# A change to a kernel

A Trainium2 kernel in Tile. Each change is traced through the code before it is run; then its result is given, and at the end why.

## The inputs

From the reference program:

~~~python
kernel_name = 'mk_prb_d1_jaxref_r8_2b400a'
_drawn_inputs = setup_inputs
def setup_inputs(seed: int=0):
    np.random.seed(seed)
    _w = jnp.asarray
    def _L0_attn_setup():
        import jax, jax.numpy as jnp
        import numpy as np
        B, S, D, H, F = (4, 1024, 128, 16, 64)
        DK = D // H
        EPS = 1e-06
        def _heads(x, W, b):
            y = jnp.einsum('bsd,de->bse', x, W) + b
            return y.reshape(x.shape[0], x.shape[1], H, DK).transpose(0, 2, 1, 3)
        key = jax.random.key(seed)
        ks = jax.random.split(key, 6)
        scale = 1.0 / np.sqrt(D)
        x = jax.random.normal(ks[0], (B, S, D), dtype=jnp.float32)
        Wq = jax.random.normal(ks[1], (D, D), dtype=jnp.float32) * scale
        Wk = jax.random.normal(ks[2], (D, D), dtype=jnp.float32) * scale
        Wv = jax.random.normal(ks[3], (D, D), dtype=jnp.float32) * scale
        Wo = jax.random.normal(ks[4], (D, D), dtype=jnp.float32) * scale
        rw = jax.random.normal(ks[5], (H, DK, F), dtype=jnp.float32) / np.sqrt(DK)
        zb = jnp.zeros((D,), dtype=jnp.float32)
        return {'x': x, 'Wq': Wq, 'bq': zb, 'Wk': Wk, 'bk': zb, 'Wv': Wv, 'bv': zb, 'Wo': Wo, 'bo': zb, 'rw': rw}
    _L0_attn_in = _L0_attn_setup()
    def _L0_ffn_setup():
        import jax, jax.numpy as jnp
        import numpy as np
        E, H, I = (8, 128, 512)
        B, S = (4, 256)
        key = jax.random.key(seed)
        k0, k1, k2, k3 = jax.random.split(key, 4)
        s = 0.02
        return {'hidden_states': jax.random.normal(k0, (B, S, H), dtype=jnp.float32), 'w1': jax.random.normal(k1, (E, H, I), dtype=jnp.float32) * s, 'b1': jnp.zeros((E, I), dtype=jnp.float32), 'w2': jax.random.normal(k2, (E, I, H), dtype=jnp.float32) * s, 'b2': jnp.zeros((E, H), dtype=jnp.float32), 'wr': jax.random.normal(k3, (H, E), dtype=jnp.float32) * s, 'br': jnp.zeros((E,), dtype=jnp.float32)}
    _L0_ffn_in = _L0_ffn_setup()
    _d = {'L0_attn_x': _L0_attn_in['x'], 'L0_attn_Wq': _L0_attn_in['Wq'], 'L0_attn_bq': _L0_attn_in['bq'], 'L0_attn_Wk': _L0_attn_in['Wk'], 'L0_attn_bk': _L0_attn_in['bk'], 'L0_attn_Wv': _L0_attn_in['Wv'], 'L0_attn_bv': _L0_attn_in['bv'], 'L0_attn_Wo': _L0_attn_in['Wo'], 'L0_attn_bo': _L0_attn_in['bo'], 'L0_attn_rw': _L0_attn_in['rw'], 'L0_ffn_w1': _L0_ffn_in['w1'], 'L0_ffn_b1': _L0_ffn_in['b1'], 'L0_ffn_w2': _L0_ffn_in['w2'], 'L0_ffn_b2': _L0_ffn_in['b2'], 'L0_ffn_wr': _L0_ffn_in['wr'], 'L0_ffn_br': _L0_ffn_in['br']}
    _x0 = _d['L0_attn_x']
    _d['L0_attn_x'] = jax.random.normal(jax.random.fold_in(jax.random.key(seed), 1), (16, 256, 128), dtype=_x0.dtype)
    del _x0
    return _d
def setup_inputs(seed=0):
    import zlib
    import numpy as np
    out = dict(_drawn_inputs(seed))
    spreads = {'L0_attn_bq': (0.0, 0.8),
     'L0_attn_bk': (0.0, 0.8),
     'L0_attn_bv': (0.0, 0.1),
     'L0_attn_bo': (0.0, 0.1),
     'L0_ffn_b1': (0.0, 0.636),
     'L0_ffn_b2': (0.0, 0.1),
     'L0_ffn_br': (0.0, 0.1)}
    factors = {}
    for name, (base, spread) in spreads.items():
        noise = np.random.default_rng([zlib.crc32(name.encode()), seed]).standard_normal(out[name].shape)
        drawn = base * np.exp(spread * noise) if base else spread * noise
        out[name] = jnp.asarray(drawn.astype(out[name].dtype))
    for name, factor in factors.items():
        out[name] = (out[name] * factor).astype(out[name].dtype)
    return out
~~~

## The kernel

This version passes the check below.

~~~python
from contextlib import ExitStack
import concourse.bass as bass
import concourse.tile as tile
from concourse import mybir
from concourse._compat import with_exitstack
from concourse.masks import make_identity, make_upper_triangular
F32 = mybir.dt.float32
I32 = mybir.dt.int32
AF = mybir.ActivationFunctionType
ALU = mybir.AluOpType
AX = mybir.AxisListType
PSUM = bass.MemoryType.PSUM
DRAM = bass.MemoryType.DRAM
P = 128
B, S, D = 16, 256, 128
NTOK = B * S
NT = NTOK // P
H, DK, F = 16, 8, 64
HF = H * F
NPAIR = H // 2
Q = 32
KW = P + 1
E, I = 8, 512
NC = I // P
NSLOT = NT + E - 1
W1O, W2O, B1O, B2O = 0, I, 2 * I, 2 * I + NC
WROW = B2O + D
EPS = 1e-6
LN_EPS = 1e-5
CHUNK_B = 4
NCHUNK = B // CHUNK_B
CT = 2 * CHUNK_B
NONE = NTOK
AHEAD = 3
FFN_FROM, FFN_TO = 4, 15
_COLS = {}
_n = 0
for _k, _w in [
    ("wv", D), ("wr", E), ("bv", D), ("br", E), ("bo", D),
    ("wq", D), ("wk", D), ("bq", 1), ("bk", 1), ("rwf", 2 * P), ("wo", D),
]:
    _COLS[_k] = (_n, _n + _w)
    _n += _w
CW = _n
CW0 = _COLS["bo"][1]
@with_exitstack
def attn_plus_top1_moe(ctx: ExitStack, tc: tile.TileContext, x, cpack, wpack, out):
    nc = tc.nc
    const = ctx.enter_context(tc.tile_pool(name="const", bufs=1))
    route = ctx.enter_context(tc.tile_pool(name="route", bufs=1))
    wpool = ctx.enter_context(tc.tile_pool(name="wpool", bufs=AHEAD + 2))
    xpool = ctx.enter_context(tc.tile_pool(name="xpool", bufs=AHEAD + 2))
    norm = ctx.enter_context(tc.tile_pool(name="norm", bufs=4))
    xnp = ctx.enter_context(tc.tile_pool(name="xnp", bufs=2))
    work = ctx.enter_context(tc.tile_pool(name="work", bufs=2))
    work3 = ctx.enter_context(tc.tile_pool(name="work3", bufs=3))
    dram = ctx.enter_context(tc.tile_pool(name="dram", bufs=1, space=DRAM))
    ps_f = ctx.enter_context(tc.tile_pool(name="ps_f", bufs=4, space=PSUM))
    ps_sm = ctx.enter_context(tc.tile_pool(name="ps_sm", bufs=3, space=PSUM))
    ps_h = ctx.enter_context(tc.tile_pool(name="ps_h", bufs=1, space=PSUM))
    x_v = x.rearrange("b (p j) d -> p b j d", j=2)
    out_v = out.rearrange("b (p j) d -> p b j d", j=2)
    xc = []
    for c in range(NCHUNK):
        t = const.tile([P, CHUNK_B, 2, D], F32, name=f"x_{c}")
        step = 2 if c == 0 else CHUNK_B
        for i in range(0, CHUNK_B, step):
            b0 = c * CHUNK_B + i
            nc.sync.dma_start(out=t[:, i : i + step], in_=x_v[:, b0 : b0 + step])
        xc.append(t)
    cw0 = const.tile([P, CW0], F32, name="cw0")
    nc.scalar.dma_start(out=cw0, in_=cpack[:, :CW0])
    cw1 = const.tile([P, CW - CW0], F32, name="cw1")
    nc.scalar.dma_start(out=cw1, in_=cpack[:, CW0:])
    def cst(k):
        a, z = _COLS[k]
        return cw0[:, a:z] if z <= CW0 else cw1[:, a - CW0 : z - CW0]
    wvr = cw0[:, : D + E]
    bv_bc, br_bc, bo_bc = cst("bv"), cst("br"), cst("bo")
    ident = const.tile([P, P], F32, name="ident")
    make_identity(nc, ident)
    tri = const.tile([P, P], F32, name="tri")
    make_upper_triangular(nc, tri, val=1.0, diag=True)
    ones = const.tile([P, P], F32, name="ones")
    nc.gpsimd.memset(ones, 1.0)
    zeros = const.tile([1, P], F32, name="zeros")
    nc.vector.memset(zeros, 0.0)
    iota_i = const.tile([P, P], I32, name="iota_i")
    nc.gpsimd.iota(iota_i, pattern=[[1, P]], base=0, channel_multiplier=0)
    iota_f = const.tile([P, P], F32, name="iota_f")
    nc.vector.tensor_copy(iota_f, iota_i)
    pid_i = const.tile([P, 1], I32, name="pid_i")
    nc.gpsimd.iota(pid_i, pattern=[[1, 1]], base=0, channel_multiplier=1)
    pid_f = const.tile([P, 1], F32, name="pid_f")
    nc.vector.tensor_copy(pid_f, pid_i)
    tok_i = const.tile([P, NT], I32, name="tok_i")
    nc.gpsimd.iota(tok_i, pattern=[[S, B], [1, 2]], base=-NONE, channel_multiplier=2)
    tok_f = const.tile([P, NT], F32, name="tok_f")
    nc.vector.tensor_copy(tok_f, tok_i)
    slot_i = const.tile([P, NSLOT], I32, name="slot_i")
    nc.gpsimd.iota(slot_i, pattern=[[P, NSLOT]], base=0, channel_multiplier=1)
    slot_f = const.tile([P, NSLOT], F32, name="slot_f")
    nc.vector.tensor_copy(slot_f, slot_i)
    hid_i = const.tile([P, 1], I32, name="hid_i")
    nc.vector.tensor_scalar(hid_i, pid_i, 3, 1, ALU.logical_shift_right, ALU.bitwise_and)
    hid_f = const.tile([P, 1], F32, name="hid_f")
    nc.vector.tensor_copy(hid_f, hid_i)
    hmask = const.tile([P, P], F32, name="hmask")
    nc.vector.tensor_scalar(hmask[:, :F], hid_f.to_broadcast([P, F]), 0.0, None, ALU.is_equal)
    nc.vector.tensor_scalar(hmask[:, F:], hid_f.to_broadcast([P, F]), 1.0, None, ALU.is_equal)
    xd = dram.tile([NTOK + 1, D], F32, name="xd")
    yd = dram.tile([NTOK + NSLOT * P, D], F32, name="yd")
    xd_v = xd[:NTOK].rearrange("(b p j) d -> p b j d", p=P, j=2)
    yd_v = yd[:NTOK].rearrange("(b p j) d -> p b j d", p=P, j=2)
    kps = []
    for i in range(2):
        t = const.tile([P, 2, NPAIR, KW], F32, name=f"kp_{i}")
        nc.gpsimd.memset(t[:, :, :, P:], EPS)
        kps.append(t)
    xnT, vaug = [], []
    lg = route.tile([P, NT, E], F32, name="lg")
    nc.sync.dma_start(out=xd[NTOK:], in_=zeros)
    def layernorm(c):
        xf = xc[c].rearrange("p b j d -> p (b j) d")
        st = norm.tile([P, CHUNK_B, 6], F32, name="st")
        for i in range(CHUNK_B):
            nc.vector.bn_stats(st[:, i, :], xc[c][:, i].rearrange("p j d -> p d j"))
        st3 = st.rearrange("p b (j s) -> p (b j) s", s=3)
        var = norm.tile([P, CT], F32, name="var")
        nc.vector.tensor_scalar(var, st3[:, :, 2], 1.0 / D, LN_EPS, ALU.mult, ALU.add)
        sd = norm.tile([P, CT], F32, name="sd")
        nc.scalar.activation(sd, var, AF.Sqrt)
        rs = norm.tile([P, CT], F32, name="rs")
        nc.vector.reciprocal(rs, sd)
        nc.vector.tensor_mul(rs, rs, var)
        nc.vector.tensor_add(sd, sd, rs)
        nc.vector.tensor_scalar_mul(sd, sd, 0.5)
        rstd = norm.tile([P, CT], F32, name="rstd")
        nc.vector.reciprocal(rstd, sd)
        nmr = norm.tile([P, CT], F32, name="nmr")
        nc.vector.scalar_tensor_tensor(nmr, st3[:, :, 1], -1.0, rstd, ALU.mult, ALU.mult)
        xn_c = xnp.tile([P, CT, D], F32, tag="xn", name="xn")
        xnT_c = xnp.tile([P, CT, P], F32, tag="xnT", name="xnT", bufs=3)
        va_c = const.tile([P, CT, NPAIR, Q], F32, name=f"va_{c}")
        nc.gpsimd.memset(va_c[:, :, :, Q // 2 :], 1.0)
        for i in range(CT):
            nc.scalar.activation(
                xn_c[:, i, :], xf[:, i, :], AF.Identity, bias=nmr[:, i : i + 1], scale=rstd[:, i : i + 1]
            )
        nc.sync.dma_start(
            out=xd_v[:, c * CHUNK_B : (c + 1) * CHUNK_B], in_=xn_c.rearrange("p (b j) d -> p b j d", j=2)
        )
        for g in range(CT // 4):
            pt = ps_sm.tile([P, 4, P], F32, tag="sm", name="pt")
            for i in range(4):
                nc.tensor.transpose(pt[:, i, :], xn_c[:, 4 * g + i, :], ident)
            nc.scalar.copy(xnT_c[:, 4 * g : 4 * g + 4, :], pt)
        for g in range(CT // 2):
            pv = ps_f.tile([P, 2, D + E], F32, tag="f", name="pv")
            for i in range(2):
                nc.tensor.matmul(pv[:, i, :], xnT_c[:, 2 * g + i, :], wvr, start=True, stop=True)
            i0 = c * CT + 2 * g
            nc.vector.tensor_add(
                lg[:, i0 : i0 + 2, :], pv[:, :, D:], br_bc.unsqueeze(1).to_broadcast([P, 2, E])
            )
            nc.vector.tensor_add(
                va_c[:, 2 * g : 2 * g + 2, :, : Q // 2],
                pv[:, :, :D].rearrange("p t (h d) -> p t h d", d=Q // 2),
                bv_bc.rearrange("p (h d) -> p h d", d=Q // 2).unsqueeze(1).to_broadcast([P, 2, NPAIR, Q // 2]),
            )
        xnT.append(xnT_c)
        vaug.append(va_c)
    rt = {}
    def routing():
        def bc_e(a):
            return a.unsqueeze(2).to_broadcast([P, NT, E])
        m1 = route.tile([P, NT], F32, name="m1")
        nc.vector.tensor_reduce(m1, lg, AX.X, ALU.max)
        oh = route.tile([P, NT, E], F32, name="oh")
        nc.vector.tensor_tensor(oh, lg, bc_e(m1), ALU.is_equal)
        rank = route.tile([P, E], F32, name="rank")
        nc.vector.tensor_scalar(rank, iota_f[:, :E], -1.0, float(E), ALU.mult, ALU.add)
        nc.vector.tensor_mul(oh, oh, rank.unsqueeze(1).to_broadcast([P, NT, E]))
        first = route.tile([P, NT], F32, name="first")
        nc.vector.tensor_reduce(first, oh, AX.X, ALU.max)
        nc.vector.tensor_tensor(oh, oh, bc_e(first), ALU.is_equal)
        ohf = oh.rearrange("p t e -> p (t e)")
        pref_ps = ps_sm.tile([P, NT, E], F32, tag="sm", name="pref_ps")
        nc.tensor.matmul(pref_ps.rearrange("p t e -> p (t e)"), tri, ohf, start=True, stop=True)
        tot_ps = ps_sm.tile([P, NT, E], F32, tag="sm", name="tot_ps")
        nc.tensor.matmul(tot_ps.rearrange("p t e -> p (t e)"), ones, ohf, start=True, stop=True)
        tot = route.tile([P, E, NT], F32, name="tot")
        nc.vector.tensor_copy(tot, tot_ps.rearrange("p t e -> p e t"))
        one_et = route.tile([P, E * NT], F32, name="one_et")
        nc.vector.memset(one_et, 1.0)
        run = route.tile([P, E, NT], F32, name="run")
        nc.vector.tensor_tensor_scan(
            run.rearrange("p e t -> p (e t)"), one_et, tot.rearrange("p e t -> p (e t)"), 0.0, ALU.mult, ALU.add
        )
        cnt = route.tile([P, E], F32, name="cnt")
        nc.vector.tensor_reduce(cnt, tot, AX.X, ALU.add)
        gt = route.tile([P, E, NT], F32, name="gt")
        edge = route.tile([P, NT], F32, name="edge")
        nc.vector.tensor_scalar_mul(edge, iota_f[:, :NT], float(P))
        nc.vector.tensor_tensor(
            gt,
            cnt.unsqueeze(2).to_broadcast([P, E, NT]),
            edge.unsqueeze(1).to_broadcast([P, E, NT]),
            ALU.is_gt,
        )
        ntile = route.tile([P, E], F32, name="ntile")
        nc.vector.tensor_reduce(ntile, gt, AX.X, ALU.add)
        cum = route.tile([P, E], F32, name="cum")
        nc.vector.tensor_tensor_scan(cum, one_et[:, :E], ntile, 0.0, ALU.mult, ALU.add)
        off = route.tile([P, E], F32, name="off")
        nc.vector.tensor_sub(off, cum, ntile)
        nc.vector.tensor_scalar(off, off, float(P), -1.0, ALU.mult, ALU.add)
        nc.vector.tensor_sub(off, off, run[:, :, NT - 1])
        nc.vector.tensor_add(off, off, cnt)
        nc.vector.tensor_sub(run, run, tot)
        nc.vector.tensor_add(run, run, off.unsqueeze(2).to_broadcast([P, E, NT]))
        slot = route.tile([P, NT, E], F32, name="slot")
        nc.vector.tensor_add(slot, pref_ps, run.rearrange("p e t -> p t e"))
        nc.vector.tensor_mul(slot, slot, oh)
        dest_f = route.tile([P, NT], F32, name="dest_f")
        nc.vector.tensor_reduce(dest_f, slot, AX.X, ALU.add)
        dest = route.tile([P, NT], I32, name="dest")
        nc.vector.tensor_copy(dest, dest_f)
        lo_i = route.tile([P, NT], I32, name="lo_i")
        nc.vector.tensor_scalar(lo_i, dest, P - 1, None, ALU.bitwise_and)
        hi_i = route.tile([P, NT], I32, name="hi_i")
        nc.vector.tensor_scalar(hi_i, dest, 7, None, ALU.logical_shift_right)
        lo_f = route.tile([P, NT], F32, name="lo_f")
        nc.vector.tensor_copy(lo_f, lo_i)
        hi_f = route.tile([P, NT], F32, name="hi_f")
        nc.vector.tensor_copy(hi_f, hi_i)
        high = route.tile([P, NT, NSLOT], F32, name="high")
        nc.vector.tensor_tensor(
            high,
            iota_f[:, :NSLOT].unsqueeze(1).to_broadcast([P, NT, NSLOT]),
            hi_f.unsqueeze(2).to_broadcast([P, NT, NSLOT]),
            ALU.is_equal,
        )
        nc.vector.tensor_mul(high, high, tok_f.unsqueeze(2).to_broadcast([P, NT, NSLOT]))
        ps_tok = ps_sm.tile([P, NSLOT], F32, tag="sm", name="ps_tok")
        for g in range(NT // CT):
            tiles = slice(g * CT, (g + 1) * CT)
            low = xnp.tile([P, CT, P], F32, tag="xn", name="low")
            nc.vector.tensor_tensor(
                low,
                iota_f.unsqueeze(1).to_broadcast([P, CT, P]),
                lo_f[:, tiles].unsqueeze(2).to_broadcast([P, CT, P]),
                ALU.is_equal,
            )
            for i in range(g * CT, (g + 1) * CT):
                nc.tensor.matmul(ps_tok, low[:, i % CT, :], high[:, i, :], start=(i == 0), stop=(i == NT - 1))
        token = route.tile([P, NSLOT], I32, name="token")
        routed = nc.vector.tensor_scalar_add(token, ps_tok, float(NONE))
        spare = route.tile([P, NSLOT], F32, name="spare")
        nc.vector.scalar_tensor_tensor(spare, ps_tok, 0.0, slot_f, ALU.is_equal, ALU.mult)
        row = route.tile([P, NSLOT], I32, name="row")
        nc.vector.scalar_tensor_tensor(row, spare, float(NONE), ps_tok, ALU.add, ALU.add)
        le = route.tile([1, NSLOT, E], F32, name="le")
        nc.vector.tensor_tensor(
            le,
            cum[:1].unsqueeze(1).to_broadcast([1, NSLOT, E]),
            iota_f[:1, :NSLOT].unsqueeze(2).to_broadcast([1, NSLOT, E]),
            ALU.is_le,
        )
        exp_f = route.tile([1, NSLOT], F32, name="exp_f")
        nc.vector.tensor_reduce(exp_f, le, AX.X, ALU.add)
        expert = route.tile([1, NSLOT], I32, name="expert")
        nc.vector.tensor_scalar_min(expert, exp_f, float(E - 1))
        lg2 = route.tile([P, NT, E], F32, name="lg2")
        nc.vector.scalar_tensor_tensor(lg2, oh, -3.0e38, lg, ALU.mult, ALU.add)
        gate = route.tile([P, NT], F32, name="gate")
        nc.vector.tensor_reduce(gate, lg2, AX.X, ALU.max)
        nc.vector.tensor_sub(gate, gate, m1)
        nc.scalar.activation(gate, gate, AF.Exp)
        nc.vector.tensor_scalar_add(gate, gate, 1.0)
        nc.vector.reciprocal(gate, gate)
        rt.update(token=token, row=row, expert=expert, gate=gate, routed=routed)
    def after(ins, earlier, why, kind=mybir.DependencyClass.Sync):
        tc.add_manual_dep(
            ins.ins,
            earlier.ins.name,
            mybir.DependencyInfo(kind, mybir.DependencyReason.DATA),
            reason=why,
        )
    proj, feats = {}, {}
    def project(k):
        c, i0 = 4 * k // CT, 4 * k % CT
        rhs = xnT[c][:, i0 : i0 + 4, :].rearrange("p t k -> p (t k)")
        res = []
        for w, bias, name in (("wk", "bk", "kT"), ("wq", "bq", "qT")):
            pp = ps_sm.tile([P, 512], F32, tag="sm", name="pp")
            nc.tensor.matmul(pp, cst(w), rhs, start=True, stop=True)
            t = work.tile([P, 4, P], F32, name=name)
            nc.scalar.activation(t.rearrange("p t k -> p (t k)"), pp, AF.Identity, bias=cst(bias))
            res.append(t)
        proj[k] = res
    def key_features(b):
        kT = proj[b // 2][0]
        kp = kps[b % 2]
        pk = [ps_f.tile([P, 2, 2 * P], F32, tag="f", name="pk") for _ in range(4)]
        for t in range(2):
            for g in range(4):
                rows = slice(Q * g, Q * g + Q)
                nc.tensor.matmul(
                    pk[g][:, t, :], kT[rows, 2 * (b % 2) + t, :], cst("rwf")[rows], start=True, stop=True
                )
        for g in range(4):
            nc.scalar.activation(
                kp[:, :, 2 * g : 2 * g + 2, :P], pk[g].rearrange("p t (j f) -> p t j f", f=P), AF.Relu
            )
    def query_features(k, i):
        qT = proj[k][1].rearrange("p t k -> p (t k)")
        if i == 0:
            feats[k] = work.tile([P, NPAIR, 4 * P], F32, name="qpT")
        pq = [ps_f.tile([P, 512], F32, tag="f", name="pq") for _ in range(4)]
        for u in range(2):
            cols = slice(u * S, (u + 1) * S)
            for g in range(4):
                rows = slice(Q * g, Q * g + Q)
                nc.tensor.matmul(
                    pq[g][:, cols],
                    cst("rwf")[rows, i * P : (i + 1) * P],
                    qT[rows, cols],
                    start=True,
                    stop=True,
                )
        for g in range(4):
            nc.vector.tensor_scalar(feats[k][:, 2 * g + i, :], pq[g], 0.0, EPS, ALU.max, ALU.add)
    state = {}
    def keys_values(b):
        c, bl = b // CHUNK_B, b % CHUNK_B
        kp = kps[b % 2]
        pkv = ps_sm.tile([P, 2, KW], F32, tag="sm", name="pkv")
        for r in range(2):
            for t in range(2):
                for q in range(4):
                    j = 4 * r + q
                    nc.tensor.matmul(
                        pkv[Q * q : Q * q + Q, r, :],
                        vaug[c][:, 2 * bl + t, j, :],
                        kp[:, t, j, :],
                        start=(t == 0),
                        stop=(t == 1),
                    )
        kvm = work.tile([P, 2, P], F32, name="kvm")
        for r in range(2):
            nc.vector.scalar_tensor_tensor(
                kvm[:, r, :], pkv[:, r, :P], pkv[:, r, P:], hmask, ALU.add, ALU.mult
            )
        state[b] = kvm
    def transpose_kv(b):
        kvm = state[b]
        pt = ps_sm.tile([P, 2, P], F32, tag="sm", name="pt_kv")
        for r in range(2):
            nc.tensor.transpose(pt[:, r, :], kvm[:, r, :], ident)
        nd = work.tile([P, 2, 4, Q], F32, name="nd")
        nc.scalar.copy(nd.rearrange("p r q c -> p r (q c)"), pt)
        state[b] = nd
    def attend(b):
        nd = state[b]
        qpT = feats[b // 2]
        cols = slice((b % 2) * S, (b % 2 + 1) * S)
        pa = ps_sm.tile([P, 2, S], F32, tag="sm", name="pa")
        for r in range(2):
            for q in range(4):
                nc.tensor.matmul(
                    pa[Q * q : Q * q + Q, r, :], nd[:, r, q, :], qpT[:, 4 * r + q, cols], start=True, stop=True
                )
        at = work.tile([P, 2, S // Q, 2, 2, DK], F32, name="at")
        nc.vector.transpose(at.rearrange("p r b a h d -> p (r b a h d)"), pa.rearrange("p r s -> p (r s)"))
        den = work.tile([P, 2, S // Q, 2], F32, name="den")
        nc.vector.tensor_scalar_add(den, at[:, :, :, 1, :, 0], EPS)
        nc.vector.reciprocal(den, den)
        att = work.tile([P, S // Q, 2, 2, DK], F32, name="att")
        for r in range(2):
            nc.vector.tensor_mul(
                att[:, :, r], at[:, r, :, 0], den[:, r].unsqueeze(3).to_broadcast([P, S // Q, 2, DK])
            )
        attT = work.tile([P, 2, P], F32, name="attT")
        nc.vector.transpose(attT.rearrange("p t k -> p (t k)"), att.rearrange("p b r h d -> p (b r h d)"))
        state[b] = attT
    def output(b):
        c, bl = b // CHUNK_B, b % CHUNK_B
        attT = state.pop(b)
        pw = ps_sm.tile([P, 2, D], F32, tag="sm", name="pw")
        for t in range(2):
            nc.tensor.matmul(pw[:, t, :], attT[:, t, :], cst("wo"), start=True, stop=True)
        nc.vector.tensor_add(xc[c][:, bl], pw, xc[c][:, bl])
    def add_bias(c):
        xf = xc[c].rearrange("p b j d -> p (b j) d")
        ins = nc.vector.tensor_add(xf, xf, bo_bc.unsqueeze(1).to_broadcast([P, CT, D]))
        after(ins, rt["routed"], "behind the routing", mybir.DependencyClass.NoSync)
    def fetch_y(b0, n):
        yg = work3.tile([P, n, 2, D], F32, name="yg")
        ins = nc.sync.dma_start(out=yg, in_=yd_v[:, b0 : b0 + n])
        for sc in scattered:
            after(ins, sc, "the rows of all tokens are in place")
        for b in range(b0, b0 + n):
            ygs[b] = yg[:, b - b0]
    def combine(b):
        c, bl = b // CHUNK_B, b % CHUNK_B
        res = work3.tile([P, 2, D], F32, name="res")
        for t in range(2):
            i = 2 * b + t
            nc.vector.scalar_tensor_tensor(
                res[:, t, :], ygs[b][:, t, :], rt["gate"][:, i : i + 1], xc[c][:, bl, t, :], ALU.mult, ALU.add
            )
        nc.sync.dma_start(out=out_v[:, b], in_=res)
    fs, ygs, scattered = {}, {}, []
    def ffn_fetch(s):
        xg = xpool.tile([P, D], F32, name="xg")
        nc.gpsimd.indirect_dma_start(
            out=xg,
            out_offset=None,
            in_=xd[:, :],
            in_offset=bass.IndirectOffsetOnAxis(ap=rt["token"][:, s : s + 1], axis=0),
        )
        w = wpool.tile([P, WROW], F32, name="w")
        e = nc.sync.value_load(rt["expert"][:1, s : s + 1], min_val=0, max_val=E - 1)
        nc.sync.dma_start(out=w, in_=wpack[bass.ds(e, 1)].rearrange("e p w -> (e p) w"))
        fs[s] = (w, xg)
    def ffn_in(s):
        w, xg = fs[s]
        pt = ps_sm.tile([P, P], F32, tag="sm", name="pt_x")
        nc.tensor.transpose(pt, xg, ident)
        xT = work3.tile([P, P], F32, name="xT")
        nc.vector.tensor_copy(xT, pt)
        fs[s] = (w, xT)
    def ffn_up(s):
        w, xT = fs[s]
        ph = ps_h.tile([P, NC, P], F32, tag="h", name="ph")
        hT = work3.tile([P, NC, P], F32, name="hT")
        for i in range(NC):
            nc.tensor.matmul(ph[:, i, :], w[:, W1O + i * P : W1O + (i + 1) * P], xT, start=True, stop=True)
        for i in range(NC):
            nc.scalar.activation(hT[:, i, :], ph[:, i, :], AF.Gelu, bias=w[:, B1O + i : B1O + i + 1])
        fs[s] = (w, hT)
    def ffn_down(s):
        w, hT = fs.pop(s)
        py = ps_sm.tile([P, D], F32, tag="sm", name="py")
        for i in range(NC):
            nc.tensor.matmul(
                py, hT[:, i, :], w[:, W2O + i * P : W2O + (i + 1) * P], start=(i == 0), stop=(i == NC - 1)
            )
        y = work3.tile([P, D], F32, name="y")
        nc.vector.tensor_add(y, py, w[:, B2O:])
        ins = nc.gpsimd.indirect_dma_start(
            out=yd[:, :],
            out_offset=bass.IndirectOffsetOnAxis(ap=rt["row"][:, s : s + 1], axis=0),
            in_=y,
            in_offset=None,
        )
        tc.declare_no_dep(ins.ins, group="rows", reason="the rows of other tokens")
        tc.add_to_no_dep_group("rows", ins.ins)
        scattered.append(ins)
    def ffn_step(s):
        if s == 0:
            for i in range(AHEAD):
                yield lambda i=i: ffn_fetch(i)
        if s + AHEAD < NSLOT:
            yield lambda: ffn_fetch(s + AHEAD)
        if s < NSLOT:
            yield lambda: ffn_in(s)
        if 0 <= s - 1 < NSLOT:
            yield lambda: ffn_up(s - 1)
        if 0 <= s - 2 < NSLOT:
            yield lambda: ffn_down(s - 2)
    def attn_step(b):
        k = b // 2
        if b < B:
            yield lambda: key_features(b)
        if 0 <= b - 1 < B:
            yield lambda: keys_values(b - 1)
        if b < B:
            yield lambda: query_features(k, b % 2)
        if 0 <= b - 2 < B:
            yield lambda: attend(b - 2)
        if 0 <= b - 1 < B:
            yield lambda: transpose_kv(b - 1)
        if b in (2, 3, 4, 5):
            yield lambda: add_bias(b - 2)
        if b % 2 == 1 and k + 1 < B // 2:
            yield lambda: project(k + 1)
        if 0 <= b - 3 < B:
            yield lambda: output(b - 3)
    layernorm(0)
    layernorm(1)
    project(0)
    ffn_units = [u for s in range(NSLOT + 2) for u in ffn_step(s)]
    n_ffn = 0
    combined = 0
    for b in range(B + 3):
        if b == 1:
            layernorm(2)
        if b == 2:
            layernorm(3)
            routing()
        units = list(attn_step(b))
        share = 0.0
        if b >= FFN_FROM:
            left = max(1, FFN_TO - b)
            share = (len(ffn_units) - n_ffn) / left / len(units)
        due = 0.0
        for u in units:
            u()
            due += share
            while due >= 1.0 and n_ffn < len(ffn_units):
                ffn_units[n_ffn]()
                n_ffn += 1
                due -= 1.0
        if b >= FFN_TO:
            while n_ffn < len(ffn_units):
                ffn_units[n_ffn]()
                n_ffn += 1
            while combined <= b - 4 and combined < 8 * (b - FFN_TO + 1):
                if combined % 2 == 0:
                    fetch_y(combined, 2)
                combine(combined)
                combined += 1
    while combined < B:
        if combined % 2 == 0:
            fetch_y(combined, 2)
        combine(combined)
        combined += 1
def kernel(**inputs):
    import numpy as np
    import concourse.bacc as bacc
    from concourse.bass_utils import run_bass_kernel_spmd
    def a(n):
        return np.asarray(inputs[n])
    rw = a("L0_attn_rw")
    cpack = np.zeros((P, CW), dtype=np.float32)
    def put(k, v):
        cpack[:, _COLS[k][0] : _COLS[k][1]] = v
    for k, n in (("wv", "attn_Wv"), ("wq", "attn_Wq"), ("wk", "attn_Wk"), ("wr", "ffn_wr")):
        put(k, a(f"L0_{n}"))
    put("wo", a("L0_attn_Wo").reshape(2, 4, 2 * DK, D).transpose(1, 0, 2, 3).reshape(D, D))
    for k, n in (("bv", "attn_bv"), ("bo", "attn_bo"), ("br", "ffn_br")):
        put(k, a(f"L0_{n}")[None, :])
    for k, n in (("bq", "attn_bq"), ("bk", "attn_bk")):
        put(k, a(f"L0_{n}")[:, None])
    for h in range(H):
        rows = slice(h * DK, (h + 1) * DK)
        cf = _COLS["rwf"][0] + (h % 4) * F
        cpack[rows, cf : cf + F] = rw[h]
    arrays = {"x": np.ascontiguousarray(a("L0_attn_x")), "cpack": cpack}
    w1 = np.asarray(inputs["L0_ffn_w1"])
    w2 = np.asarray(inputs["L0_ffn_w2"]).reshape(E, NC, P, D).transpose(0, 2, 1, 3).reshape(E, P, NC * D)
    b1 = np.asarray(inputs["L0_ffn_b1"]).reshape(E, NC, P).transpose(0, 2, 1)
    b2 = np.broadcast_to(np.asarray(inputs["L0_ffn_b2"])[:, None, :], (E, P, D))
    arrays["wpack"] = np.ascontiguousarray(np.concatenate([w1, w2, b1, b2], axis=2))
    nc = bacc.Bacc("TRN2", target_bir_lowering=False, num_devices=1)
    fed, args = {}, []
    for n, v in arrays.items():
        fed[f"in_{n}_dram"] = v
        args.append(nc.dram_tensor(f"in_{n}_dram", v.shape, mybir.dt.from_np(v.dtype), kind="ExternalInput").ap())
    out = nc.dram_tensor("out_dram", (B, S, D), F32, kind="ExternalOutput").ap()
    with tile.TileContext(nc) as tc:
        attn_plus_top1_moe(tc, *args, out)
    r = run_bass_kernel_spmd(nc, [fed], core_ids=[0])
    return r.results[0]["out_dram"]
~~~

## The check

Each version is built for the chip and then run in the instruction-level simulator with its race detector on. The run must end, and the outputs must be finite and agree with the reference within bounds. A version can fail by a data race, a semaphore race, a deadlock, NaN or inf, wrong values, a read of memory that it has not written, or a refusal by the build. The simulator fills memory that was never written with NaN and refuses most reads of bytes that still belong to an earlier tile. Tile gives a tile its slot at its first write; tiles of one tag take their slots in the order in which the code first writes them, while other ready work may be reordered; a deadlock over slots is found when the kernel is built. The race detector takes semaphore waits and drains, with what follows from them, as order. Queue order serves between TensorE's matmuls and transposes, except in the row-tile case below; on another engine it does not order a compute instruction's write after an earlier compute instruction's read, whatever the distance. It also counts as data races, when nothing orders them, two engines on one PSUM bank and 32-partition quadrant, reads included; two matmuls from different row tiles of one tiling mode into one bank and quadrant; and two Pool instructions in which different Q7 cores both read or both write the same 16 partitions, the cores being counted from each operand's start partition. A wait on an engine's compute instruction covers its earlier compute instructions. Most reads of SBUF or PSUM bytes last written under another tensor's name are refused, padding included.

## Change 1, to the kernel above

~~~diff
--- before.py
+++ after.py
@@ -32,7 +32,7 @@
 CT = 2 * CHUNK_B
 NONE = NTOK
 AHEAD = 3
-FFN_FROM, FFN_TO = 4, 15
+FFN_FROM, FFN_TO = 3, 14
 _COLS = {}
 _n = 0
 for _k, _w in [
@@ -120,7 +120,8 @@
     xnT, vaug = [], []
     lg = route.tile([P, NT, E], F32, name="lg")
     nc.sync.dma_start(out=xd[NTOK:], in_=zeros)
-    def layernorm(c):
+    stats = {}
+    def statistics(c):
         xf = xc[c].rearrange("p b j d -> p (b j) d")
         st = norm.tile([P, CHUNK_B, 6], F32, name="st")
         for i in range(CHUNK_B):
@@ -139,6 +140,9 @@
         nc.vector.reciprocal(rstd, sd)
         nmr = norm.tile([P, CT], F32, name="nmr")
         nc.vector.scalar_tensor_tensor(nmr, st3[:, :, 1], -1.0, rstd, ALU.mult, ALU.mult)
+        stats[c] = (xf, rstd, nmr)
+    def layernorm(c):
+        xf, rstd, nmr = stats[c]
         xn_c = xnp.tile([P, CT, D], F32, tag="xn", name="xn")
         xnT_c = xnp.tile([P, CT, P], F32, tag="xnT", name="xnT", bufs=3)
         va_c = const.tile([P, CT, NPAIR, Q], F32, name=f"va_{c}")
@@ -190,7 +194,9 @@
         tot_ps = ps_sm.tile([P, NT, E], F32, tag="sm", name="tot_ps")
         nc.tensor.matmul(tot_ps.rearrange("p t e -> p (t e)"), ones, ohf, start=True, stop=True)
         tot = route.tile([P, E, NT], F32, name="tot")
-        nc.vector.tensor_copy(tot, tot_ps.rearrange("p t e -> p e t"))
+        nc.scalar.copy(tot, tot_ps.rearrange("p t e -> p e t"))
+        pref = route.tile([P, NT, E], F32, name="pref")
+        nc.scalar.copy(pref, pref_ps)
         one_et = route.tile([P, E * NT], F32, name="one_et")
         nc.vector.memset(one_et, 1.0)
         run = route.tile([P, E, NT], F32, name="run")
@@ -220,7 +226,7 @@
         nc.vector.tensor_sub(run, run, tot)
         nc.vector.tensor_add(run, run, off.unsqueeze(2).to_broadcast([P, E, NT]))
         slot = route.tile([P, NT, E], F32, name="slot")
-        nc.vector.tensor_add(slot, pref_ps, run.rearrange("p e t -> p t e"))
+        nc.vector.tensor_add(slot, pref, run.rearrange("p e t -> p t e"))
         nc.vector.tensor_mul(slot, slot, oh)
         dest_f = route.tile([P, NT], F32, name="dest_f")
         nc.vector.tensor_reduce(dest_f, slot, AX.X, ALU.add)
@@ -242,18 +248,22 @@
             ALU.is_equal,
         )
         nc.vector.tensor_mul(high, high, tok_f.unsqueeze(2).to_broadcast([P, NT, NSLOT]))
-        ps_tok = ps_sm.tile([P, NSLOT], F32, tag="sm", name="ps_tok")
-        for g in range(NT // CT):
-            tiles = slice(g * CT, (g + 1) * CT)
-            low = xnp.tile([P, CT, P], F32, tag="xn", name="low")
-            nc.vector.tensor_tensor(
-                low,
-                iota_f.unsqueeze(1).to_broadcast([P, CT, P]),
-                lo_f[:, tiles].unsqueeze(2).to_broadcast([P, CT, P]),
-                ALU.is_equal,
-            )
-            for i in range(g * CT, (g + 1) * CT):
-                nc.tensor.matmul(ps_tok, low[:, i % CT, :], high[:, i, :], start=(i == 0), stop=(i == NT - 1))
+        rt.update(lo_f=lo_f, high=high, oh=oh, m1=m1, cum=cum)
+        rt["ps_tok"] = ps_h.tile([P, NSLOT], F32, tag="h", name="ps_tok")
+    def invert(g):
+        ps_tok, lo_f, high = rt["ps_tok"], rt["lo_f"], rt["high"]
+        tiles = slice(g * CT, (g + 1) * CT)
+        low = xnp.tile([P, CT, P], F32, tag="xn", name="low")
+        nc.vector.tensor_tensor(
+            low,
+            iota_f.unsqueeze(1).to_broadcast([P, CT, P]),
+            lo_f[:, tiles].unsqueeze(2).to_broadcast([P, CT, P]),
+            ALU.is_equal,
+        )
+        for i in range(g * CT, (g + 1) * CT):
+            nc.tensor.matmul(ps_tok, low[:, i % CT, :], high[:, i, :], start=(i == 0), stop=(i == NT - 1))
+    def slots():
+        ps_tok, cum = rt["ps_tok"], rt["cum"]
         token = route.tile([P, NSLOT], I32, name="token")
         routed = nc.vector.tensor_scalar_add(token, ps_tok, float(NONE))
         spare = route.tile([P, NSLOT], F32, name="spare")
@@ -271,6 +281,9 @@
         nc.vector.tensor_reduce(exp_f, le, AX.X, ALU.add)
         expert = route.tile([1, NSLOT], I32, name="expert")
         nc.vector.tensor_scalar_min(expert, exp_f, float(E - 1))
+        rt.update(token=token, row=row, expert=expert, routed=routed)
+    def gates():
+        oh, m1 = rt["oh"], rt["m1"]
         lg2 = route.tile([P, NT, E], F32, name="lg2")
         nc.vector.scalar_tensor_tensor(lg2, oh, -3.0e38, lg, ALU.mult, ALU.add)
         gate = route.tile([P, NT], F32, name="gate")
@@ -279,7 +292,7 @@
         nc.scalar.activation(gate, gate, AF.Exp)
         nc.vector.tensor_scalar_add(gate, gate, 1.0)
         nc.vector.reciprocal(gate, gate)
-        rt.update(token=token, row=row, expert=expert, gate=gate, routed=routed)
+        rt["gate"] = gate
     def after(ins, earlier, why, kind=mybir.DependencyClass.Sync):
         tc.add_manual_dep(
             ins.ins,
@@ -476,10 +489,10 @@
             yield lambda: key_features(b)
         if 0 <= b - 1 < B:
             yield lambda: keys_values(b - 1)
+        if 0 <= b - 2 < B:
+            yield lambda: attend(b - 2)
         if b < B:
             yield lambda: query_features(k, b % 2)
-        if 0 <= b - 2 < B:
-            yield lambda: attend(b - 2)
         if 0 <= b - 1 < B:
             yield lambda: transpose_kv(b - 1)
         if b in (2, 3, 4, 5):
@@ -488,19 +501,20 @@
             yield lambda: project(k + 1)
         if 0 <= b - 3 < B:
             yield lambda: output(b - 3)
-    layernorm(0)
-    layernorm(1)
+    for c in range(NCHUNK):
+        statistics(c)
+    for c in range(NCHUNK):
+        layernorm(c)
     project(0)
+    routing()
     ffn_units = [u for s in range(NSLOT + 2) for u in ffn_step(s)]
     n_ffn = 0
     combined = 0
     for b in range(B + 3):
+        units = list(attn_step(b))
         if b == 1:
-            layernorm(2)
-        if b == 2:
-            layernorm(3)
-            routing()
-        units = list(attn_step(b))
+            units[1:1] = [lambda: invert(0), lambda: invert(1)]
+            units[4:4] = [lambda: invert(2), lambda: invert(3), slots, gates]
         share = 0.0
         if b >= FFN_FROM:
             left = max(1, FFN_TO - b)
~~~

### Trace

1. The diff, in order.
 - `FFN_FROM, FFN_TO = 3, 14`: the trips that receive FFN units and combines.
 - `layernorm` is split: `statistics(c)` writes the `norm` tiles (bufs=4) and keeps `(xf, rstd, nmr)` in `stats`. `layernorm(c)` writes `xn` (2 slots), `xnT` (bufs=3), `va_c`, `lg`, and PSUM tags "sm" and "f".
 - Routing: ScalarE copies `tot_ps` to `tot` and `pref_ps` to the new `pref` [P, 32, 8]; `slot` reads `pref`.
 - `ps_tok` moves from "sm" to the `ps_h` tag "h" (1 slot). The rest of routing becomes `invert(g)`, `slots()` and `gates()`.
 - `attn_step`: `attend(b - 2)` moves ahead of `query_features`.
 - Main order: four `statistics`, four `layernorm`, `project(0)`, `routing()`, then the loop; trip 1 receives the inserted units.

2. FFN range. At b=3 the first units are four `ffn_fetch` calls, which read `rt["token"]` and `rt["expert"]`. These are set by `slots` in trip 1. `left = max(1, 14 - 3) = 11`, and at b>=14 the rest drains before any `fetch_y`. For b=14, `combined <= 10` and `combined < 8`, so batches 0 to 7 are combined, whose `output` ran by trip 10. At b=15 the first bound allows up to 11, and `output(11)` ran in trip 14. The pair `fetch_y` waits on every entry of `scattered`. This range closes.

3. `norm` slots. Do all four `statistics` results stay live? Each tag (`st`, `var`, `sd`, `rs`, `rstd`, `nmr`) is allocated once per chunk, four in all, with bufs=4. No slot is reused, so `rstd` and `nmr` of chunk 0 are intact when `layernorm(0)` reads them. `xf` is only a view of `xc[c]`. Closed.

4. ScalarE copies. `tot` is [P, E, NT] and its source is `tot_ps` rearranged to the same shape; `pref` matches `pref_ps`. ScalarE may read PSUM and write fp32 to SBUF. `pref` is written whole, 256 elements, before `slot` reads it. It adds 1 KiB per partition. Legal and initialised.

5. `ps_tok` in tag "h". [P, 39] fp32 is 156 bytes, one bank. Its first writer is `invert(0)` with `start=(i == 0)`, and its last readers are in `slots`. The first `ph` comes from `ffn_up(0)`, after that in the code. PSUM remains 4+3+1 = 8 banks. The accumulation group spans the four `invert` calls, but nothing else uses that bank meanwhile. `low` takes tag "xn" with 2 slots; each is read by matmuls in the same call. Closed.

6. Inserted units at b=1. The list is key_features(1), keys_values(0), query_features(0,1), transpose_kv(0), project(1). After `units[1:1]` and `units[4:4]` it becomes key_features(1), invert(0), invert(1), keys_values(0), invert(2), invert(3), slots, gates, query_features, transpose_kv(0), project(1). `rt["routed"]` exists before `add_bias(0)` in trip 2. Names resolve.

7. `attend` before `query_features`. At b=2 `attend(0)` reads `feats[0]`, complete after trips 0 and 1. `feats[1]` is created later in trip 2, with 2 slots. Closed.

8. `xnT` lifetimes: `xnT_c = xnp.tile([P, CT, P], F32, tag="xnT", name="xnT", bufs=3)`, four tiles over three slots. Chunks 0, 1 and 2 take slots 0, 1 and 2. Chunk 3's first write, `nc.scalar.copy(xnT_c[:, 4 * g : 4 * g + 4, :], pt)`, needs chunk 0's tile released, that is, after all its readers. Which are they? Besides the `pv` matmuls, `project(k)` has `c, i0 = 4 * k // CT, 4 * k % CT`. With CT=8, k=0 gives c=0, i0=0; k=1 gives c=0, i0=4; k=2 gives c=1. So `project(0)` and `project(1)` both read `xnT[0]`. Before the change `layernorm(3)` was written at b=2, after `project(1)` at the end of trip 1. Now it precedes both.

9. Can the scheduler lift `project(0)` over the blocked copy? Its input is ready, and it needs "sm" slots. `layernorm(3)` writes two `pt` tiles first: their transposes read only `xn_c` and `ident`, so both get filled and hold two of three slots while their copies wait. The third slot serves `pp` for `wk`, then `pp` for `wq`, each evacuated to `kT` and `qT`. So `project(0)` alone might get through by reordering.

10. Can `project(1)` be lifted too? Its `pp` tiles are tag "sm". First writes in a tag follow code order, so they come after `pref_ps` and `tot_ps` of `routing()`, and after `pkv` and `pt_kv` of trip 1. The matmul into `pref_ps` reads `ohf`, built from `m1` and the whole of `lg`. Entries 24 to 31 of `lg` come from `pv` in `layernorm(3)`, whose matmul reads `xnT_c` of chunk 3.

11. The chain therefore closes: the chunk 3 copy waits for the slot of `xnT[0]`; that slot waits for `project(1)`; its `pp` waits behind the first write of `pref_ps`; `pref_ps` waits for `lg`; `lg` waits for the chunk 3 copy. No link depends on timing. A second chain exists through tag "f": `pv` of chunk 3 must be first written before the `pk` tiles of trip 0, so `key_features(0)` stalls, and with it `kp`, `keys_values(0)` and its `pkv`, which also precedes `pp` of `project(1)` in "sm".

12. Would another slot rescue it? The tag carries `bufs=3` explicitly, and no hunk alters that. `xn` with 2 slots is no help, being another tag: its chunk 1 tile is freed by its transposes and its store to `xd`.

13. Weighing: the arithmetic, the operand legality, the names and the FFN range hold. The slot cycle over "xnT" is met on every schedule and is found while slots are assigned, before any value is computed. The forecast is that the build reports a deadlock.

Verdict before the run: it deadlocks (chance of passing: 3 in 100).

### Result

The version deadlocked.

~~~text
DeadlockException: Deadlock detected!
Tile xnT_356 (needed by I-373, InstTensorCopy from kernel.py::161) is waiting for a slot of tag 'xnT' (without tag= or offset=, a tile's tag is its name) of pool 'xnp' (bufs=3); all of that tag's slots are held by xnT_221, xnT_266, xnT_311.
If the tiles on a line above must be live at the same time, raise bufs= for their tag or give some of them another tag.
  line 577, in kernel: with tile.TileContext(nc) as tc:
~~~

## Trying a fix

Steps 8 to 11 found it: waiting xnT_356 is chunk 3's tile, and the holders xnT_221, xnT_266 and xnT_311 are chunks 0 to 2. Both chunk 0 projections must precede `layernorm(3)`; a fourth buffer would add 4096 bytes per partition, exceeding roughly 2 KiB counted free.

~~~diff
--- before.py
+++ after.py
@@ -498,5 +498,5 @@
         if b in (2, 3, 4, 5):
             yield lambda: add_bias(b - 2)
-        if b % 2 == 1 and k + 1 < B // 2:
+        if b % 2 == 1 and 0 < k < B // 2 - 1:
             yield lambda: project(k + 1)
         if 0 <= b - 3 < B:
@@ -505,6 +505,8 @@
         statistics(c)
     for c in range(NCHUNK):
+        if c == NCHUNK - 1:
+            project(0)
+            project(1)
         layernorm(c)
-    project(0)
     routing()
     ffn_units = [u for s in range(NSLOT + 2) for u in ffn_step(s)]
~~~

All readers of chunk 0's `xnT` are now written before chunk 3 needs its slot, and their `pp` tiles precede routing in tag "sm". `kT` and `qT` hold exactly two projections; `project(2)` still comes in trip 3, after the readers of `project(0)`. The insertion indices in trip 1 stay valid. SBUF does not grow. A race or space fault hidden by the deadlock remains possible, but a pass is likely. Chance of passing: 88 in 100.

The patched version passed the check.

The run confirms that writing both chunk 0 projections ahead of `layernorm(3)` removes the cycle in the build; the run after it was in the simulator. The patch cures the fault and keeps most of the change. It gives up `project(1)` in trip 1: both `kT` and `qT` slots fill before the loop, and chunk 3's transposes queue behind the projections in "sm". A fourth `xnT` buffer is another place, with space freed elsewhere. The word "must" in the try is too strict: by the reasoning of step 9, both projections written after `layernorm(3)` but ahead of `routing()` might also get through on the third "sm" slot; that order was not run.

## Why change 1 failed

The deciding rule is that tiles of one tag are first written in code order, and that a slot frees only after the last reader of the tile in it. Both come from Tile's slot assignment. In the earlier passing kernel `layernorm(3)` stood in trip 2, after `project(1)`, so three `xnT` slots sufficed and the oldest tile had no reader left to come.

On a chip. The build stops while the instructions are being ordered, so no program exists and nothing reaches a chip.

The trace in hindsight. The forecast was right. Steps 8 to 11 decided it and hold. The message confirms the tag, the count of three and a copy as the waiting instruction; the links through "sm" and "f" come from the code. The patched version keeps the split routing, the "h" bank for `ps_tok`, the moved `attend` and the FFN range, and passes the check with them.

To carry over. When producers of a rotating tag are moved ahead of readers of its older tiles, count the tiles written before the last reader of the oldest one, and follow whether that reader is itself queued, through data or the code order of a tag, behind the blocked write.
